# A change to a kernel

A Trainium2 kernel in raw Bass. Each change is traced through the code before it is run; then its result is given, and at the end why.

## The inputs

The reference program's inputs, by name, type and shape:

~~~text
x: float32 [2, 2048, 512]
ctx_1024: float32 [2, 77, 512]
g_xattn: float32 [1]
g_ffn: float32 [1]
L0_xattn_w_q: float32 [512, 512]
L0_xattn_w_k: float32 [512, 512]
L0_xattn_w_v: float32 [512, 512]
L0_xattn_w_o: float32 [512, 512]
L0_ffn_W_fc: float32 [2048, 512]
L0_ffn_ln_w: float32 [2048]
L0_ffn_ln_b: float32 [2048]
L0_ffn_W_proj: float32 [512, 2048]
~~~

## The kernel

This version passes the check below. Parts that the changes do not touch are left out, as marked.

~~~python
import concourse.bass as bass
from concourse import mybir
from contextlib import ExitStack
P = 128
B, T, D = 2, 2048, 512
S = 77
NH, HD = 16, 32
HF = 2048
DB = D // P
HB = HF // P
NP = T // P
HS = NH * S
NJ = -(-HS // P)
HPB = P // HD
VW = HD + 1
NCHUNK = 16
CW = 2 * HF * D // P // NCHUNK
GT = 4
NG = 2 * NP // GT
AHEAD = 3
LN_EPS = 1e-5
GAMMA_EPS = 1e-6
X_SCALE = 2.0 ** 11
W_SCALE = 2.0 ** 15
Q_SHIFT = 2.0 ** -20
P_SCALE = 2.0 ** 12
G_SCALE = 2.0 ** 6
S_SCALE = (2.0 ** 2, 2.0 ** -7)
QKV_ORDER = ((0, 0), (0, 1), (1, 0))
def heads_of(j):
    return P * j // S, min((P * j + P - 1) // S, NH - 1)
def rows_of(j):
    return min(P, HS - P * j)
SIDE = 6
LAST = 2 * SIDE
def head_at(t, r):
    return SIDE * (r // 2) + 2 * t + r % 2 if t < DB - 1 else LAST + r
def build(nc, x, ctx_t, wq_t, wk_t, wv_t, wo_t, w_ffn, lnw, lnb, gates, out):
    f32, f16, bf16 = mybir.dt.float32, mybir.dt.float16, mybir.dt.bfloat16
    ALU = mybir.AluOpType
    ACT = mybir.ActivationFunctionType
    AX = mybir.AxisListType
# ... lines 43 to 47 left out
    with keep:
        def sb(stack, name, shape, dt=f32):
            return stack.enter_context(nc.sbuf_tensor(name, shape, dt))
        def sem(name):
            return keep.enter_context(nc.semaphore(name))
# ... lines 53 to 57 left out
        ones = sb(keep, "ones", [P, P])
        thr = sb(keep, "thr", [P, 2, 2])
# ... lines 60 to 72 left out
        NT = 2 * NP
# ... lines 74 to 86 left out
        Z_BANKS = (6, 0)
# ... lines 88 to 100 left out
        def scale_x(i):
            nc.vector.wait_ge(rs_ready, i + 1)
            for s in range(2):
                nc.vector.tensor_scalar(xn[:, s, :], xs[:, ds(i, 1), s, :].rearrange("p a n -> p (a n)"),
                                        mv[:, s, 0:1], rs[:, s:s + 1], ALU.subtract, ALU.mult).then_inc(xn_ready, 1)
# ... lines 106 to 118 left out
        def scale_group(g, tiles=range(GT)):
            nc.vector.wait_ge(g_rs_ready, g)
            for tt in tiles:
                nc.vector.tensor_scalar(g_xn[:, tt, :], xs_tiles[:, ds(GT * g + tt, 1), :].rearrange("p a n -> p (a n)"),
                                        g_mv[:, tt, 0:1], g_rs[:, tt:tt + 1], ALU.subtract, ALU.mult).then_inc(g_xn_ready, 1)
# ... lines 124 to 129 left out
        with att:
# ... lines 131 to 143 left out
            psum = keep.enter_context(nc.psum_tensor("psum", [P, 8 * 512], f32))
# ... lines 145 to 152 left out
            def transpose_x(i, s, to):
                nc.tensor.wait_ge(xn_ready, 2 * i + s + 1)
                for k in range(DB):
                    last = nc.tensor.transpose(to[:, k * P:(k + 1) * P], xn[:, s, k * P:(k + 1) * P], ident[:])
                last.then_inc(xt_prod, 1)
            def project_q(i, half, par, to, turned=False):
                if turned:
                    for s in range(2):
                        nc.tensor.wait_ge(ax_turned[s], 16 * i - 16)
                else:
                    nc.tensor.wait_ge(xt_ready, 2 * i + 2)
                for t in range(2 * half, 2 * half + 2):
                    for n, (a, b) in enumerate(QKV_ORDER):
                        for k in range(DB):
                            last = nc.tensor.matmul(to[:, (t % 2) * 2 * P:(t % 2 + 1) * 2 * P],
                                                    wq[:, a, k, t * P:(t + 1) * P], xts[par][:, b, k, :],
                                                    start=(n == 0 and k == 0), stop=(n == 2 and k == DB - 1))
                last.then_inc(q_prod, 1)
            def scores(i, s, par, to):
                q = qs[par]
                nc.tensor.wait_ge(q_ready, 2 * i + 2)
                for t in range(DB - 1):
                    for n, (a, b) in enumerate(QKV_ORDER):
                        for k in range(2):
                            rows, h0 = slice(2 * HD * k, 2 * HD * (k + 1)), SIDE * k + 2 * t
                            last = nc.tensor.matmul(to[:, 512 * k + 2 * t * S:512 * k + 2 * (t + 1) * S],
                                                    q[rows, a, t, s * P:(s + 1) * P], kd[rows, b, s, h0 * S:(h0 + 2) * S],
                                                    start=(n == 0), stop=(n == 2))
                last.then_inc(sc_prod, 1)
                for n, (a, b) in enumerate(QKV_ORDER):
                    last = nc.tensor.matmul(to[:, 1024:1024 + HPB * S], q[:, a, DB - 1, s * P:(s + 1) * P],
                                            kd[:, b, s, LAST * S:HS], start=(n == 0), stop=(n == 2))
                last.then_inc(sc_prod, 1)
            def x_high(i, s, bank_):
                nc.scalar.wait_ge(xt_prod, 2 * i + s + 1)
                nc.scalar.copy(xts[i][:, 0, :, s * P:(s + 1) * P],
                               bank_[:, :].rearrange("p (k n) -> p k n", k=DB)).then_inc(xt_hi, 1)
            def x_low(i, s, bank_):
                nc.vector.wait_ge(xt_hi, 2 * i + s + 1)
                nc.vector.tensor_tensor(xts[i][:, 1, :, s * P:(s + 1) * P], bank_[:, :].rearrange("p (k n) -> p k n", k=DB),
                                        xts[i][:, 0, :, s * P:(s + 1) * P], ALU.subtract).then_inc(xt_ready, 1)
            def q_high(i, half, par, bank_):
                nc.scalar.wait_ge(q_prod, 2 * i + half + 1)
                nc.scalar.mul(qs[par][:, 0, 2 * half:2 * half + 2, :],
                              bank_[:, :].rearrange("p (t n) -> p t n", t=2), Q_SHIFT).then_inc(q_hi, 1)
            def q_low(i, half, par, bank_):
                nc.vector.wait_ge(q_hi, 2 * i + half + 1)
                nc.vector.scalar_tensor_tensor(qs[par][:, 1, 2 * half:2 * half + 2, :].rearrange("p t n -> p (t n)"),
                                               bank_[:, :], Q_SHIFT,
                                               qs[par][:, 0, 2 * half:2 * half + 2, :].rearrange("p t n -> p (t n)"),
                                               ALU.mult, ALU.subtract).then_inc(q_ready, 1)
            def scale_x_on_act(i, s):
                nc.scalar.wait_ge(shift_ready, i - AHEAD + 1)
                nc.scalar.wait_ge(ax_lo, 2 * i - 5 + s)
                nc.scalar.wait_ge(ax_turned[s], 16 * i - 32)
                again = isinstance(i, int) and i >= NP
                tile = xs[:, ds(i - NP if again else i, 1), s, :].rearrange("p a n -> p (a n)")
                full = nc.scalar.activation(xn[:, s, :], tile, ACT.Identity, bias=shift[:, s:s + 1], scale=rs[:, s:s + 1])
                if again:
                    full.then_inc(g_xn_ready, 1)
                nc.scalar.activation(axh[:, s, 0, :], tile, ACT.Identity, bias=shift[:, s:s + 1],
                                     scale=rs[:, s:s + 1]).then_inc(ax_hi, 1)
            tmp = ExitStack()
            with tmp:
# ... lines 217 to 224 left out
                KS = 256
                k_ps = psum[:, 0:DB * KS].rearrange("p (t n) -> p t n", t=DB)[:, :, 0:2 * S]
                v_ps = psum[0:S, 1024:2048].rearrange("p (b n) -> p b n", b=2)
                ROW_BANKS = (T2, Q, T1, O)
                X0_BANKS, Q0_BANKS, X1_BANKS = (T2, Q), (T1, O), (psum[:, 0:512], psum[:, 512:1024])
                NJH = NJ // 2
                TOPS = ((0, 1, Q), (3, 4, O), (1, 3, T2), (4, 5, Q))
# ... lines 232 to 242 left out
                def kd_grid(part, r):
                    rows = kd[HD * r:HD * (r + 1), part]
                    pairs = rows[:, :, 0:LAST * S].rearrange("p b (k t q s) -> p b k t q s", k=2, t=DB - 1, q=2)
                    fours = rows[:, :, LAST * S:HS].rearrange("p b (q s) -> p b q s", q=HPB)
                    return pairs[:, :, r // 2, :, r % 2, :], fours[:, :, r, :]
                def k_rows(h):
                    return ks[HD * h:HD * (h + 1)].rearrange("p t (b s) -> p b t s", b=2)
                ROWS = [(part, b, half) for part in range(2) for b in range(2) for half in range(2)]
                with nc.Block() as block:
# ... lines 252 to 281 left out
                        def rstd(i):
                            pool.wait_ge(ve_ready, i + 1)
                            g.tensor_tensor(rs[:], ve[:], neg_half[:, 0:2], ALU.pow).then_inc(rs_ready, 1)
                        def kd_low(h):
                            pool.wait_ge(kd_hi, h + 1)
                            if h:
                                pool.wait_ge(kd_lo, h)
                            (hi, hi4), (lo, lo4), k = kd_grid(0, h), kd_grid(1, h), k_rows(h)
                            for b in range(2):
                                g.tensor_tensor(lo[:, b], k[:, b, 0:DB - 1], hi[:, b], ALU.subtract)
                            g.tensor_tensor(lo4, k[:, :, DB - 1], hi4, ALU.subtract).then_inc(kd_lo, 1)
# ... lines 293 to 300 left out
                    def _(pe):
# ... lines 302 to 310 left out
                        def spread_top(n, ready, count):
                            c0, c1, bank_ = TOPS[n]
                            pe.wait_ge(ready, count)
                            for c in range(c0, c1):
                                last = mm(bank_[0:1, P * (c - c0):P * (c - c0 + 1)], mx[:, c:c + 1], ident[:],
                                          start=True, stop=True)
                            last.then_inc(mx_row, 1)
                            pe.wait_ge(top_found, n + 1)
                            mm(bank_[:, 2 * P:2 * P + c1 - c0], ones[0:1, :], tops[0:1, c0:c1],
                               start=True, stop=True).then_inc(top_spread, 1)
                        def project_v(b):
                            for k in range(DB):
                                last = mm(v_ps[:, b, :], cx[:, k, b * S:(b + 1) * S], wv_r[:, k, :],
                                          start=(k == 0), stop=(k == DB - 1))
                            last.then_inc(v_prod, 1)
# ... lines 326 to 340 left out
                        pe.wait_ge(spread_made, 1)
                        pe.wait_ge(q_ready, 2)
                        for n, (part, b, half) in enumerate(ROWS):
                            pe.wait_ge(*((vs_hi, 1) if part == 0 else (vs_lo, 1)))
# ... lines 345 to 388 left out
                    def _(dve):
                        v = nc.vector
                        def find_top(n):
                            c0, c1, bank_ = TOPS[n]
                            dve.wait_ge(mx_row, n + 1)
                            v.tensor_reduce(tops[0:1, c0:c1], bank_[0:1, 0:P * (c1 - c0)].rearrange("p (c k) -> p c k", k=P),
                                            AX.X, ALU.max).then_inc(top_found, 1)
                        def scale_of(n, seq):
                            c0, c1, bank_ = TOPS[n]
                            dve.wait_ge(top_spread, n + 1)
                            v.tensor_scalar(big[:, c0:c1], bank_[:, 2 * P:2 * P + c1 - c0], 1e-30, None, ALU.max).then_inc(seq, 1)
                            dve.wait_ge(seq, 1)
                            v.reciprocal(inv[:, c0:c1], big[:, c0:c1]).then_inc(seq, 1)
                            dve.wait_ge(seq, 2)
                            return v.tensor_scalar(sc[:, c0:c1], inv[:, c0:c1], W_SCALE, None, ALU.mult)
                        def w_low(w, raw, k, scale):
                            return v.scalar_tensor_tensor(w[:, 1, k], raw[:, k], scale, w[:, 0, k], ALU.mult, ALU.subtract)
                        def max_of(c, values):
                            return v.tensor_reduce(mx[0:values.shape[0], c:c + 1], values, AX.XY, ALU.max, apply_absolute_value=True)
# ... lines 408 to 437 left out
                        dve.wait_ge(s_small, 48)
                        v.tensor_reduce(mx[:, 2:3], lnw_s[:], AX.X, ALU.max, apply_absolute_value=True).then_inc(max_o, 1)
                        dve.wait_ge(s_x1, 16)
                        norm_x(1)
# ... lines 442 to 467 left out
                        v.tensor_tensor(prod[:, 0:1], big[:, 0:1], big[:, 3:4], ALU.mult)
                        v.tensor_tensor(prod[:, 1:2], big[:, 1:2], big[:, 4:5], ALU.mult).then_inc(pseq, 1)
                        dve.wait_ge(pseq, 1)
                        v.tensor_scalar(esc[:], prod[:, 0:1], HD ** -0.5 / (X_SCALE * W_SCALE * Q_SHIFT * W_SCALE), None, ALU.mult)
                        v.tensor_scalar(osc[:], prod[:, 1:2], th[:, 0:1], 1.0 / (W_SCALE * W_SCALE), ALU.mult, ALU.mult)
            run = ExitStack()
            with run:
                pr = sb(run, "pr", [P, 2, NJ * P])
                mxs = sb(run, "mxs", [P, 2, NH])
                pt = sb(run, "pt", [P, 2, 2, NJ * P], f16)
                rc = sb(run, "rc", [P, 2, NH])
                o = sb(run, "o", [P, 2, D])
                ot = sb(run, "ot", [P, 2, 2, DB, P], f16)
                wc = [sb(run, f"wc{k}", [P, CW]) for k in range(2)]
                wf = wt[:].rearrange("p k n -> p (k n)").bitcast(f32).rearrange("p (k a n) -> p k a n", k=4, a=2)
                asum = sb(run, "asum", [P, 8])
                gelu_pad = sb(run, "gelu_pad", [P, 1])
                asum2 = sb(run, "asum2", [P, 2])
                PW = 4
                wb = sb(run, "wb", [P, 2, CW], f16)
                branch = sb(run, "branch", [P, 2, D])
                CHUNKS = (0, 0, 0, 1, 2, 1, 1, 2, 1, 1, 2, 1, 1, 2, 1, 0)
                def chunks_of(n):
                    chunks = range(sum(CHUNKS[0:n // 2]), sum(CHUNKS[0:n // 2 + 1]))
                    return chunks[n % 2:n % 2 + 1]
                PT_BLOCKS = ((0, 4), (4, 8), (8, NJ))
                P_BANKS = (T0, T1, T2)
                V_BANKS = (T0, T1)
                V_BOTH = psum[:, 3 * 512:5 * 512].rearrange("p (a c) -> p a c", a=2)[:, :, 0:8 * VW].rearrange(
                    "p a (h c) -> p a h c", h=8)
                OT_LAST, O_LAST = sc_ps[:, 512:1024], sc_ps[:, 1024:1536]
                NL = 2 * NP - 1
                TURNS = 3
                (maxd, shifted,
                 expd, pt_prod, pt_hi, pt_ready, pv_prod, rcp, normed, ot_prod, ot_hi, ot_ready, o_prod, x_done, x_added,
                 wo_hi, wo_lo, abs_done, asum_done, g_prod, tseq, thr_made, w_cmp, w_done, pr_zero) = (sem("a_" + n) for n in (
                    "maxima", "scores_shifted", "exp_done", "pt_product", "pt_hi", "pt_ready",
                    "pv_product", "rcp_done", "o_normed", "ot_product", "ot_hi", "ot_ready", "o_product", "x_done", "x_added",
                    "wo_hi", "wo_lo", "abs_done", "abs_sums_added", "gamma_product", "threshold_seq", "thresholds_made", "w_compared", "w_done", "pr_zeroed"))
                oh_hi, oh_lo = sem("a_o_halves_hi"), sem("a_o_halves_lo")
                o_turned = [sem("a_o_turned0"), sem("a_o_turned1")]
                w_in, wf_in = ([sem(f"a_{n}{k}") for k in range(2)] for n in ("w_in", "wf_in"))
                with nc.Block() as block:
                    @block.sync
                    def _(sp):
                        def load_x(i):
                            sp.dma_start(xs[:, i:i + 1], x_v[:, i:i + 1]).then_inc(x_in, 16)
                        def load_sum(c):
                            if c == 1:
                                sp.wait_ge(wo_lo, 1)
                            if c >= 2:
                                sp.wait_ge(abs_done, c - 1)
                            sp.dma_start(wf[:, 2 + c % 2], w_ffn[2 * c:2 * c + 2].rearrange("c p n -> p c n")).then_inc(wf_in[c % 2], 16)
                        def load_chunk(c):
                            if c >= 2:
                                sp.wait_ge(w_done, c - 1)
                            sp.dma_start(wc[c % 2][:], w_ffn[c:c + 1].rearrange("c p n -> p (c n)")).then_inc(w_in[c % 2], 16)
                        def turn_x(i, s):
                            sp.wait_ge(ax_lo, 2 * (i - 2) + s + 1)
                            if i < NP:
                                sp.wait_ge(q_prod, 2 * i - 2)
                                to = xts[i % 2][:, :, :, s * P:(s + 1) * P]
                            else:
                                sp.wait_ge(q_prod, 2 * NP)
                                to = g_xt[:, :, :, (2 * (i - NP) + s) * P:(2 * (i - NP) + s + 1) * P]
                            sp.dma_start_transpose(to.rearrange("p a k n -> p (a k) n"),
                                                   axh[:, s].rearrange("p a n -> p (a n)")).then_inc(ax_turned[s], 16)
                        load_sum(0)
                        load_chunk(0)
                        load_chunk(1)
                        def turn_o(n):
                            s = n % 2
                            sp.wait_ge(oh_lo, n + 1)
                            if n >= 2:
                                sp.wait_ge(o_prod, n - 1)
                            sp.dma_start_transpose(ot[:, s].rearrange("p a k n -> p (a k) n"),
                                                   oh[:, s].rearrange("p a n -> p (a n)")).then_inc(o_turned[s], 16)
                        for i in range(NP):
                            if i:
                                turn_o(2 * i - 2)
                            turn_x(i + 2, 0)
                            if i < PW:
                                load_sum(2 * i + 1)
                            if i + 5 < NP:
                                sp.wait_ge(x_in, 16 * i + 48)
                                load_x(i + 5)
                            if i:
                                for c in range(sum(CHUNKS[0:i - 1]), sum(CHUNKS[0:i])):
                                    if c + 2 < NCHUNK:
                                        load_chunk(c + 2)
                                turn_o(2 * i - 1)
# ... lines 559 to 562 left out
                    def _(pool):
                        g = nc.gpsimd
                        def rstd(i):
                            pool.wait_ge(aseq, 2 * i + 2)
                            pool.wait_ge(ax_hi, 2 * i - 4)
                            g.tensor_scalar(less_mean[:], mv[:, :, 0], -1.0, None, ALU.mult)
                            g.tensor_scalar(ve[:], mv[:, :, 1], LN_EPS, X_SCALE ** -2, ALU.add, ALU.mult).then_inc(ve_ready, 1)
                            pool.wait_ge(ve_ready, i + 1)
                            g.tensor_tensor(rs[:], ve[:], neg_half[:, 0:2], ALU.pow).then_inc(rs_ready, 1)
                            pool.wait_ge(rs_ready, i + 1)
                            g.tensor_tensor(shift[:], less_mean[:], rs[:], ALU.mult).then_inc(shift_ready, 1)
                        def x_low(i, s):
                            pool.wait_ge(ax_hi, 2 * i - 4 + s + 1)
                            g.tensor_tensor(axh[:, s, 1, :], xn[:, s, :], axh[:, s, 0, :], ALU.subtract).then_inc(ax_lo, 1)
                        def o_low(n):
                            pool.wait_ge(oh_hi, n + 1)
                            g.tensor_tensor(oh[:, n % 2, 1], o[:, n % 2], oh[:, n % 2, 0], ALU.subtract).then_inc(oh_lo, 1)
                        def add_branch(n):
                            pool.wait_ge(x_done, n + 1)
                            tile = xs[:, n // 2, n % 2, :]
                            g.tensor_tensor(tile, tile, branch[:, n % 2, :], ALU.add).then_inc(x_added, 1)
                        def group_rstd(n):
                            pool.wait_ge(g_ve_ready, n)
                            g.tensor_tensor(g_rs[:], g_ve[:], neg_half[:, 0:GT], ALU.pow).then_inc(g_rs_ready, 1)
                        def weights_below(c):
                            w = c // 8
                            pool.wait_ge(w_in[c % 2], 16 * (c // 2) + 16)
                            if c % 8 == 0:
                                pool.wait_ge(thr_made, w + 1)
                            if c >= 2:
                                pool.wait_ge(w_done, c - 1)
                            g.tensor_scalar(wb[:, c % 2], wc[c % 2][:], thr[:, 1, w:w + 1], None, ALU.is_lt).then_inc(w_cmp, 1)
                        def weight_pieces():
                            g.tensor_scalar(wsc[:], lnw_s[:], inv[:, 2:3], G_SCALE, ALU.mult, ALU.mult).then_inc(fseq, 1)
# ... lines 597 to 628 left out
                    def _(pe):
                        mm = nc.tensor.matmul
                        def transpose_p(n, s):
                            pe.wait_ge(expd, n + 1)
                            if not (isinstance(n, int) and n == 0):
                                pe.wait_ge(normed, n)
                            for c, (j0, j1) in enumerate(PT_BLOCKS):
                                for j in range(j0, j1):
                                    last = nc.tensor.transpose(P_BANKS[c][:, (j - j0) * P:(j - j0 + 1) * P],
                                                               pr[:, s, P * j:P * (j + 1)], ident[:])
                                last.then_inc(pt_prod, 1)
# ... lines 640 to 656 left out
                        def transpose_o(n, s, to):
                            pe.wait_ge(normed, n + 1)
                            if to is O:
                                pe.wait_ge(x_done, n)
                            for k in range(DB):
                                last = nc.tensor.transpose(to[:, k * P:(k + 1) * P], o[:, s, k * P:(k + 1) * P], ident[:])
                            last.then_inc(ot_prod, 1)
                        def project_o(n, s, to=O, products=range(3), pair=None):
                            if pair is None:
                                pe.wait_ge(ot_ready, n - NL + 2)
                            else:
                                pe.wait_ge(o_turned[s], 16 * pair + 16)
                                if not (isinstance(n, int) and n == 0):
                                    pe.wait_ge(x_done, n)
                            for m in products:
                                a, b = QKV_ORDER[m]
                                for k in range(DB):
                                    last = mm(to[:, :], ot[:, s, a, k, :], wo[:, b, k, :],
                                              start=(m == 0 and k == 0), stop=(m == 2 and k == DB - 1))
                            if 2 in products:
                                last.then_inc(o_prod, 1)
                        def first_up(h):
                            for s in range(2):
                                pe.wait_ge(ax_turned[s], 16 * NP)
                            pe.wait_ge(w_done, NCHUNK // 2)
                            to = psum[:, 512 * Z_BANKS[h]:512 * (Z_BANKS[h] + 1)]
                            for k in range(DB):
                                for a in range(2):
                                    last = mm(to, wfc[:, k, h * P:(h + 1) * P], g_xt[:, a, k, :],
                                              start=(k == 0 and a == 0), stop=(k == DB - 1 and a == 1))
                            last.then_inc(z_prod, 1)
                        def gamma_sums(w):
                            pe.wait_ge(asum_done, w + 1)
                            mm(Q[:, 0:1], ones[:], asum2[:, w:w + 1], start=True, stop=True).then_inc(g_prod, 1)
                        def half(i, s, par, n=None, gamma=None):
                            n = 2 * i + s
                            known = n if isinstance(n, int) else 4
                            if known:
                                pe.wait_ge(shifted, n)
                                scores(i, s, par, sc_ps)
                            if gamma is not None:
                                pe.wait_ge(q_ready, n + 2)
                                gamma_sums(gamma)
                            if known >= 1:
                                transpose_p(n - 1, 1 - s)
                            pe.wait_ge(q_ready, n + 2)
                            if gamma is not None:
                                pe.wait_ge(thr_made, gamma + 1)
                            project_q(i + 1, s, 1 - par, Q, turned=(known >= 2))
                            if known == 3:
                                pe.wait_ge(wo_lo, 1)
                            if known >= 3:
                                project_o(n - 3, 1 - s, pair=i - 2 + s)
                            if known >= 1:
                                weigh_v(n - 1, 1 - s)
                        def last_half(s):
                            n = NL - 1 + s
                            pe.wait_ge(shifted, n)
                            scores(NP - 1, s, 1, sc_ps)
                            transpose_p(n - 1, 1 - s)
                            project_o(n - 3, 1 - s, pair=NP - 3 + s)
                            weigh_v(n - 1, 1 - s)
                        pe.wait_ge(pr_zero, 1)
                        for i in range(PW + 1):
                            half(i, 0, i % 2)
                            half(i, 1, i % 2, gamma={PW // 2: 0, PW: 1}.get(i))
                        with pe.Fori(0, TURNS) as m:
                            for k in range(2):
                                for s in range(2):
                                    half(2 * m + PW + 1 + k, s, (PW + 1 + k) % 2)
                        for i in range(PW + 1 + 2 * TURNS, NP - 1):
                            half(i, 0, i % 2)
                            half(i, 1, i % 2)
                        last_half(0)
                        last_half(1)
                        project_o(NL - 2, 1, pair=NP - 2)
                        transpose_p(NL, 1)
                        transpose_o(NL - 1, 0, O)
                        pe.wait_ge(q_ready, 2 * NP)
                        first_up(0)
                        weigh_v(NL, 1)
# ... lines 738 to 743 left out
                    def _(act):
                        a = nc.scalar
                        def exp(n, s):
                            act.wait_ge(shifted, n + 1)
                            a.activation(pr[:, s, 0:HS], pr[:, s, 0:HS], ACT.Exp, scale=esc[:]).then_inc(expd, 1)
                        def p_high(n, s):
                            for c, (j0, j1) in enumerate(PT_BLOCKS):
                                act.wait_ge(pt_prod, 3 * n + c + 1)
                                a.mul(pt[:, s, 0, P * j0:P * j1], P_BANKS[c][:, 0:P * (j1 - j0)], P_SCALE).then_inc(pt_hi, 1)
                        def o_high(n, s, pair, known):
                            act.wait_ge(normed, n + 1)
                            if known >= 2:
                                act.wait_ge(o_turned[s], 16 * pair)
                            a.copy(oh[:, s, 0], o[:, s]).then_inc(oh_hi, 1)
                        def o_high_last(n, s, at):
                            act.wait_ge(ot_prod, n - NL + 2)
                            a.copy(ot[:, s, 0].rearrange("p k n -> p (k n)"), at[:, :]).then_inc(ot_hi, 1)
                        def o_out(n, s, known):
                            act.wait_ge(o_prod, n + 1)
                            if known >= 2:
                                act.wait_ge(x_added, n - 1)
                            a.activation(branch[:, s, :], O[:, :], ACT.Copy, scale=osc[:]).then_inc(x_done, 1)
                        def abs_sum(c):
                            act.wait_ge(wf_in[c % 2], 16 * (c // 2) + 16)
                            a.activation(wf[:, 2 + c % 2], wf[:, 2 + c % 2], ACT.Abs, accum_out=asum[:, c:c + 1]).then_inc(abs_done, 1)
                        def half(i, s, par, sums=False):
                            n = 2 * i + s
                            known = n if isinstance(n, int) else 8
                            if known >= 2:
                                o_high(n - 2, s, i - 1, known - 2)
                            if known >= 1:
                                p_high(n - 1, 1 - s)
                            exp(n, s)
                            q_high(i + 1, s, 1 - par, Q)
                            if known:
                                scale_x_on_act(i + AHEAD - 1 + s, 1 - s)
                            if known >= 3:
                                o_out(n - 3, 1 - s, known - 3)
                            if sums:
                                abs_sum(n)
                        def last_half(s):
                            n = NL - 1 + s
                            o_high(n - 2, s, NP - 2, n - 2)
                            p_high(n - 1, 1 - s)
                            exp(n, s)
                            if s == 0:
                                scale_x_on_act(NP + 1, 1)
                            o_out(n - 3, 1 - s, n - 3)
# ... lines 792 to 812 left out
                    def _(dve):
# ... lines 814 to 830 left out
                        def p_low(n, s):
                            for c, (j0, j1) in enumerate(PT_BLOCKS):
                                dve.wait_ge(pt_hi, 3 * n + c + 1)
                                v.scalar_tensor_tensor(pt[:, s, 1, P * j0:P * j1], P_BANKS[c][:, 0:P * (j1 - j0)], P_SCALE,
                                                       pt[:, s, 0, P * j0:P * j1], ALU.mult, ALU.subtract).then_inc(pt_ready, 1)
                        def norm_o(n, s):
                            dve.wait_ge(pv_prod, n + 1)
                            sums, values = V_BOTH[:, :, :, HD], V_BOTH[:, :, :, 0:HD]
                            v.reciprocal(rc[:, s, :].rearrange("p (a h) -> p a h", a=2), sums).then_inc(rcp, 1)
                            dve.wait_ge(rcp, n + 1)
                            v.tensor_tensor(o[:, s, :].rearrange("p (a h c) -> p a h c", a=2, h=8), values,
                                            rc[:, s, :].rearrange("p (a h) -> p a h", a=2).unsqueeze(3).broadcast_to([P, 2, 8, HD]),
                                            ALU.mult).then_inc(normed, 1)
                        def o_low_last(n, s, at):
                            dve.wait_ge(ot_hi, n - NL + 2)
                            v.tensor_tensor(ot[:, s, 1].rearrange("p k n -> p (k n)"), at[:, :],
                                            ot[:, s, 0].rearrange("p k n -> p (k n)"), ALU.subtract).then_inc(ot_ready, 1)
                        def ternarize(c):
                            w = c // 8
                            dve.wait_ge(w_cmp, c + 1)
                            v.scalar_tensor_tensor(wt[:, c, :], wc[c % 2][:], thr[:, 0, w:w + 1], wb[:, c % 2],
                                                   ALU.is_gt, ALU.subtract).then_inc(w_done, 1)
                        def add_branch(n, s, at):
                            dve.wait_ge(o_prod, n + 1)
                            tile = xs[:, n // 2, s, :]
                            v.scalar_tensor_tensor(tile, at[:, :], osc[:], tile, ALU.mult, ALU.add).then_inc(x_done, 1)
                        def add_sums(w):
                            dve.wait_ge(abs_done, PW * (w + 1))
                            v.tensor_reduce(asum2[:, w:w + 1], asum[:, PW * w:PW * (w + 1)], AX.X, ALU.add).then_inc(asum_done, 1)
                        def thresholds(w):
                            dve.wait_ge(g_prod, w + 1)
                            v.tensor_scalar(thr[:, 0, w:w + 1], Q[:, 0:1], 1.0 / (HF * D), GAMMA_EPS, ALU.mult, ALU.add).then_inc(tseq, 1)
                            dve.wait_ge(tseq, 2 * w + 1)
                            v.tensor_scalar(thr[:, 1, w:w + 1], thr[:, 0, w:w + 1], -0.5, None, ALU.mult).then_inc(tseq, 1)
                            dve.wait_ge(tseq, 2 * w + 2)
                            v.tensor_scalar(thr[:, 0, w:w + 1], thr[:, 1, w:w + 1], -1.0, None, ALU.mult).then_inc(thr_made, 1)
                        def stats_ahead(i, s):
                            j = i + AHEAD
                            again = isinstance(i, int) and j >= NP
                            if again:
                                dve.wait_ge(x_added, 2 * (j - NP) + s + 1)
                            elif s == 0:
                                dve.wait_ge(x_in, 16 * i + 32)
                            last = v.bn_stats(st[:, s, :], xs[:, ds(j - NP if again else j, 1), s, :].rearrange("p a n -> p (a n)"))
                            if s:
                                last.then_inc(aseq, 1)
                                dve.wait_ge(shift_ready, i)
                                dve.wait_ge(aseq, 2 * j + 1)
                                v.memset(pad[:], 0.0)
                                for k in range(2):
                                    last = v.bn_aggr(mv[:, k, :], st[:, k, :])
                                last.then_inc(aseq, 1)
                        def half(i, s, par, stats, gamma=None):
                            n = 2 * i + s
                            known = n if isinstance(n, int) else 4
                            if gamma is not None:
                                add_sums(gamma)
                            shift_scores(n, s)
                            if gamma is not None:
                                thresholds(gamma)
                            if not known:
                                dve.wait_ge(x_in, 32)
                                norm_x(AHEAD, for_pool=True)
                                dve.wait_ge(aseq, 2 * AHEAD + 2)
                            if known >= 1:
                                p_low(n - 1, 1 - s)
                            q_low(i + 1, s, 1 - par, Q)
                            if stats:
                                stats(i + 1, s)
                            if known >= 1:
                                for c in chunks_of(n - 1):
                                    ternarize(c)
                            if known >= 1:
                                norm_o(n - 1, 1 - s)
                        def last_half(s):
                            n = NL - 1 + s
                            shift_scores(n, s)
                            p_low(n - 1, 1 - s)
                            norm_o(n - 1, 1 - s)
# ... lines 910 to 928 left out
        with ffn:
            GR = 8
            NZ = 2
            DQ = HB // GT
            LEAD = 6
            NORM_AT = 4
# ... lines 935 to 964 left out
            def in_pairs(eng, group, last):
                with eng.Fori(0, last // 2) as m:
                    group(2 * m + 1, 1)
                    group(2 * m + 2, 0)
            with nc.Block() as block:
                @block.sync
                def _(sp):
                    def turn(g, tt):
                        n = GT * (g - 1) + tt + 1
                        if tt == 0 and g > 1:
                            sp.wait_ge(z_prod, HB * (g - 1))
                        sp.wait_ge(xh_ready, n)
                        sp.dma_start_transpose(g_xts[g % 2][:, 0, :, tt * P:(tt + 1) * P], xh[:, 0, tt % 2, :]).then_inc(x_turned[tt % 2], 16)
                        sp.wait_ge(xl_ready, n)
                        sp.dma_start_transpose(g_xts[g % 2][:, 1, :, tt * P:(tt + 1) * P], xh[:, 1, tt % 2, :]).then_inc(x_turned[tt % 2], 16)
                    def store(g, tt):
                        sp.wait_ge(ob_ready, GT * g + tt + 1)
                        sp.dma_start(out_v[:, 2 * g + tt // 2:2 * g + tt // 2 + 1, tt % 2, :],
                                     ob[:, tt % 2:tt % 2 + 1, :]).then_inc(stored[tt % 2], 16)
# ... lines 984 to 989 left out
                    for tt in range(GT):
                        sp.wait_ge(ob_ready, GT * (NG - 1) + tt + 1)
                        sp.dma_start(out_v[:, NP - 2 + tt // 2:NP - 1 + tt // 2, tt % 2, :], t1[:, tt:tt + 1, :]).then_inc(last_stored, 16)
                    for k in range(2):
                        sp.wait_ge(stored[k], 16 * (NT - GT) // 2)
                    sp.wait_ge(last_stored, 16 * GT)
                @block.gpsimd
                def _(pool):
# ... lines 998 to 1004 left out
                    def rstd(g):
                        pool.wait_ge(g_ve_ready, g)
                        g_.tensor_tensor(g_rs[:], g_ve[:], neg_half[:, 0:GT], ALU.pow).then_inc(g_rs_ready, 1)
                    def bias(g, tt):
                        if tt == 0:
                            pool.wait_ge(c_done, 1)
                            pool.wait_ge(g_xn_ready, GT * g + GT)
                        tile = xs_tiles[:, ds(GT * g + tt, 1), :].rearrange("p a n -> p (a n)")
                        g_.tensor_tensor(tile, tile, cb[:], ALU.add).then_inc(x_biased, 1)
                    def group(g, norm_ahead=True):
                        for h in range(HB):
                            if norm_ahead and h == NORM_AT + GT:
                                rstd(g + 2)
                            if 8 <= h < 8 + GT:
                                bias(g, h - 8)
                        pool.wait_ge(ge_ready, g + 1)
                        g_.tensor_tensor(grs[:], ge[:], neg_half[:, 0:GT], ALU.pow).then_inc(grs_ready, 1)
# ... lines 1022 to 1026 left out
                def _(pe):
                    mm = nc.tensor.matmul
                    def up(g, par, h, first):
                        if not (first and h < NZ):
                            pe.wait_ge(gelu_done, HB * g + h - NZ + 1)
                        for k in range(DB):
                            for a in range(2):
                                last = mm(Z[h % NZ][:, :], wfc[:, k, h * P:(h + 1) * P], g_xts[par][:, a, k, :],
                                          start=(k == 0 and a == 0), stop=(k == DB - 1 and a == 1))
                        last.then_inc(z_prod, 1)
                    def down(g, q, tt, first):
                        if q == 0 and not first:
                            pe.wait_ge(r_read, GT * g + tt - GT + 1)
                        if tt == 0:
                            pe.wait_ge(gw_ready, HB * g + DQ * (q + 1))
                        for h in range(DQ * q, DQ * (q + 1)):
                            for a in range(2):
                                last = mm(R[tt][:, :], gw[:, a, h, tt * P:(tt + 1) * P], wpr[:, h, :],
                                          start=(h == 0 and a == 0), stop=(h == HB - 1 and a == 1))
                        if q == HB // DQ - 1:
                            last.then_inc(r_prod, 1)
                    def token_sums(g, first):
                        pe.wait_ge(sums_lo, 2 * g + 2)
                        if first:
                            pe.wait_ge(c_done, 1)
                        else:
                            pe.wait_ge(sums_out, g)
                        for k in range(2):
                            for tt in range(GT):
                                for a in range(2):
                                    last = mm(SB[:, k * GT + tt:k * GT + tt + 1], s12_half[:, a, k, tt * P:(tt + 1) * P], ones_h[:],
                                              start=(a == 0), stop=(a == 1))
                        last.then_inc(st_prod, 1)
                    def column_sums():
                        pe.wait_ge(pieces, 1)
                        for h in range(HB):
                            last = mm(XB[0:6, :], parts[:, h, :], wpr[:, h, :], start=(h == 0), stop=(h == HB - 1))
                        last.then_inc(c6, 1)
                    def spread_sums():
                        pe.wait_ge(c6_out, 1)
                        pe.wait_ge(picked, 2)
                        mm(SB[:, :], pick[:, 0, :], colsum, start=True, stop=True)
                        mm(XB[:, :], pick[:, 1, :], colsum, start=True, stop=True).then_inc(cwb, 1)
                    def group(g, par, first=False):
                        if first:
                            column_sums()
# ... lines 1073 to 1090 left out
                def _(act):
                    a_ = nc.scalar
                    def x_high(g, tt, first):
                        act.wait_ge(g_xn_ready, GT * g + tt + 1)
                        if not (first and tt < 2):
                            act.wait_ge(x_turned[tt % 2], 16 * GT * (g - 1) + 32 * (tt // 2))
                        a_.copy(xh[:, 0, tt % 2, :], g_xn[:, tt, :]).then_inc(xh_ready, 1)
                    def gelu(g, h, first):
                        act.wait_ge(z_prod, HB * g + h + 1)
                        if not (first and h < GR):
                            act.wait_ge(s1_done, HB * g + h - GR + 1)
                        a_.activation(gf[:, h % GR], Z[h % NZ][:, :], ACT.Gelu, scale=1.0 / X_SCALE).then_inc(gelu_done, 1)
                    def weigh_high(g, h, first):
                        act.wait_ge(gelu_done, HB * g + h + 1)
                        if h == 0 and not first:
                            act.wait_ge(r_prod, GT * g)
                        a_.activation(gw[:, 0, h, :], gf[:, h % GR], ACT.Copy, scale=wsc[:, h:h + 1]).then_inc(gw_hi, 1)
                    def square(g, h, first):
                        if not (first and h < 4):
                            act.wait_ge(s2_done, HB * g + h - 3)
                        a_.activation(sq[:, h % 4], gf[:, h % GR], ACT.Square).then_inc(sq_done, 1)
                    def sum_high(g, k, first):
                        act.wait_ge((s1_done, s2_done)[k], HB * g + HB)
                        if k == 0 and not first:
                            act.wait_ge(st_prod, g)
                        a_.mul(s12_half[:, 0, k, :], s12[:, k, :], S_SCALE[k]).then_inc(sums_hi, 1)
                    def group(g, par, first=False, final=False):
                        for h in range(HB):
                            gelu(g, h, first)
                            weigh_high(g, h, first)
                            square(g, h, first)
                            if not final and h in (9, 11, 13, 15):
                                x_high(g + 1, (h - 9) // 2, first)
                        sum_high(g, 0, first)
                        sum_high(g, 1, first)
# ... lines 1126 to 1129 left out
                def _(dve):
                    v = nc.vector
                    def x_low(g, tt):
                        dve.wait_ge(xh_ready, GT * (g - 1) + tt + 1)
                        v.tensor_tensor(xh[:, 1, tt % 2, :], g_xn[:, tt, :], xh[:, 0, tt % 2, :], ALU.subtract).then_inc(xl_ready, 1)
                    def weigh_low(g, h):
                        dve.wait_ge(gw_hi, HB * g + h + 1)
                        v.scalar_tensor_tensor(gw[:, 1, h, :], gf[:, h % GR], wsc[:, h:h + 1], gw[:, 0, h, :],
                                               ALU.mult, ALU.subtract).then_inc(gw_ready, 1)
                    def add_sum(g, h):
                        if h == 1:
                            v.tensor_tensor(s12[:, 0], gf[:, 0], gf[:, 1], ALU.add).then_inc(s1_done, 2)
                        elif h:
                            dve.wait_ge(s1_done, HB * g + h)
                            v.tensor_tensor(s12[:, 0], s12[:, 0], gf[:, h % GR], ALU.add).then_inc(s1_done, 1)
                    def add_square(g, h):
                        dve.wait_ge(sq_done, HB * g + h + 1)
                        if h == 1:
                            v.tensor_tensor(s12[:, 1], sq[:, 0], sq[:, 1], ALU.add).then_inc(s2_done, 2)
                        elif h:
                            dve.wait_ge(s2_done, HB * g + h)
                            v.tensor_tensor(s12[:, 1], s12[:, 1], sq[:, h % 4], ALU.add).then_inc(s2_done, 1)
                    def sum_low(g, k):
                        dve.wait_ge(sums_hi, 2 * g + k + 1)
                        v.scalar_tensor_tensor(s12_half[:, 1, k, :], s12[:, k, :], S_SCALE[k], s12_half[:, 0, k, :],
                                               ALU.mult, ALU.subtract).then_inc(sums_lo, 1)
                    def moments(g):
                        sum_low(g, 0)
                        sum_low(g, 1)
                        dve.wait_ge(st_prod, g + 1)
                        v.tensor_scalar(negm[:], SB[:, 0:GT], -1.0 / (HF * S_SCALE[0]), None, ALU.mult).then_inc(sseq, 1)
                        dve.wait_ge(sseq, 2 * g + 1)
                        v.tensor_tensor(m2[:], negm[:], negm[:], ALU.mult).then_inc(sseq, 1)
                        dve.wait_ge(sseq, 2 * g + 2)
                        v.scalar_tensor_tensor(ge[:], SB[:, GT:2 * GT], 1.0 / (HF * S_SCALE[1]), m2[:], ALU.mult, ALU.subtract).then_inc(sums_out, 1)
                        dve.wait_ge(sums_out, g + 1)
                        v.tensor_scalar(ge[:], ge[:], 0.0, LN_EPS, ALU.max, ALU.add).then_inc(ge_ready, 1)
                    def take_out(g, tt):
                        dve.wait_ge(r_prod, GT * g + tt + 1)
                        v.scalar_tensor_tensor(t1[:, tt, :], cw[:], negm[:, tt:tt + 1], R[tt][:, :], ALU.mult, ALU.add).then_inc(r_read, 1)
                    def final_scale(g):
                        dve.wait_ge(grs_ready, g + 1)
                        v.tensor_scalar(gr[:], grs[:], fsc[:], None, ALU.mult).then_inc(fin, 1)
                    def finish(g, tt, first):
                        n = GT * g + tt
                        if tt == 0:
                            dve.wait_ge(fin, g + 1)
                            dve.wait_ge(r_read, GT * g + GT)
                        dve.wait_ge(x_biased, n + 1)
                        if not (first and tt < 2):
                            dve.wait_ge(stored[tt % 2], 16 * (2 * g + tt // 2))
                        v.scalar_tensor_tensor(ob[:, tt % 2, :], t1[:, tt, :], gr[:, tt:tt + 1],
                                               xs_tiles[:, ds(n, 1), :].rearrange("p a n -> p (a n)"), ALU.mult, ALU.add).then_inc(ob_ready, 1)
                    def finish_in_place(g, tt):
                        n = GT * g + tt
                        if tt == 0:
                            dve.wait_ge(fin, g + 1)
                        dve.wait_ge(r_read, n + 1)
                        dve.wait_ge(x_biased, n + 1)
                        v.scalar_tensor_tensor(t1[:, tt, :], t1[:, tt, :], gr[:, tt:tt + 1],
                                               xs_tiles[:, ds(n, 1), :].rearrange("p a n -> p (a n)"), ALU.mult, ALU.add).then_inc(ob_ready, 1)
                    def group(g, par, first=False, second=False, final=False, norm_ahead=True):
                        for h in range(HB):
                            weigh_low(g, h)
# ... lines 1194 to 1203 left out
                            if first and h == 4:
                                dve.wait_ge(cwb, 1)
                                v.tensor_copy(cw[:], SB[:, :])
                                v.tensor_scalar(cb[:], XB[:, :], th[:, 1:2], None, ALU.mult).then_inc(c_done, 1)
                            if norm_ahead and NORM_AT <= h < NORM_AT + GT:
                                norm_group(g + 2, (h - NORM_AT,), rest=(h == NORM_AT + GT - 1))
# ... lines 1210 to 1237 left out
def kernel(**inputs):
# ... lines 1239 to 1241 left out
    def a(name):
        return np.asarray(inputs[name])
    def turned(name):
        return np.ascontiguousarray(a(name).T)
    heads = [head_at(t, r) for t in range(DB) for r in range(HPB)]
    def by_block(w):
        return np.ascontiguousarray(w.reshape(D, NH, HD)[:, heads].reshape(D, D))
# ... lines 1249 to 1261 left out
    args = [nc.dram_tensor(n, v.shape, mybir.dt.from_np(v.dtype), kind="ExternalInput").ap() for n, v in arrays.items()]
    out = nc.dram_tensor("out", (B, T, D), mybir.dt.float32, kind="ExternalOutput").ap()
# ... lines 1264 to 1267 left out
~~~

## The check

Each version is built for the chip and then run in the instruction-level simulator with its race detector on. The run must end, and the outputs must be finite and agree with the reference within bounds. A version can fail by a data race, a semaphore race, a deadlock, NaN or inf, wrong values, a read of memory that it has not written, or a refusal by the build. The simulator fills memory that was never written with NaN and refuses most reads of bytes that still belong to an earlier tile.

## Change 1, to the kernel above

~~~diff
--- before.py
+++ after.py
@@ -492,6 +492,7 @@
                     return chunks[n % 2:n % 2 + 1]
                 PT_BLOCKS = ((0, 4), (4, 8), (8, NJ))
                 P_BANKS = (T0, T1, T2)
+                SPREAD = T2[:, 384:385]
                 V_BANKS = (T0, T1)
                 V_BOTH = psum[:, 3 * 512:5 * 512].rearrange("p (a c) -> p a c", a=2)[:, :, 0:8 * VW].rearrange(
                     "p a (h c) -> p a h c", h=8)
@@ -528,7 +529,7 @@
                                 sp.wait_ge(q_prod, 2 * i - 2)
                                 to = xts[i % 2][:, :, :, s * P:(s + 1) * P]
                             else:
-                                sp.wait_ge(q_prod, 2 * NP)
+                                sp.wait_ge(q_prod, 2 * NP - 2)
                                 to = g_xt[:, :, :, (2 * (i - NP) + s) * P:(2 * (i - NP) + s + 1) * P]
                             sp.dma_start_transpose(to.rearrange("p a k n -> p (a k) n"),
                                                    axh[:, s].rearrange("p a n -> p (a n)")).then_inc(ax_turned[s], 16)
@@ -687,7 +688,7 @@
                             last.then_inc(z_prod, 1)
                         def gamma_sums(w):
                             pe.wait_ge(asum_done, w + 1)
-                            mm(Q[:, 0:1], ones[:], asum2[:, w:w + 1], start=True, stop=True).then_inc(g_prod, 1)
+                            mm(SPREAD, ones[:], asum2[:, w:w + 1], start=True, stop=True).then_inc(g_prod, 1)
                         def half(i, s, par, n=None, gamma=None):
                             n = 2 * i + s
                             known = n if isinstance(n, int) else 4
@@ -695,13 +696,10 @@
                                 pe.wait_ge(shifted, n)
                                 scores(i, s, par, sc_ps)
                             if gamma is not None:
-                                pe.wait_ge(q_ready, n + 2)
                                 gamma_sums(gamma)
                             if known >= 1:
                                 transpose_p(n - 1, 1 - s)
                             pe.wait_ge(q_ready, n + 2)
-                            if gamma is not None:
-                                pe.wait_ge(thr_made, gamma + 1)
                             project_q(i + 1, s, 1 - par, Q, turned=(known >= 2))
                             if known == 3:
                                 pe.wait_ge(wo_lo, 1)
@@ -859,7 +857,7 @@
                             v.tensor_reduce(asum2[:, w:w + 1], asum[:, PW * w:PW * (w + 1)], AX.X, ALU.add).then_inc(asum_done, 1)
                         def thresholds(w):
                             dve.wait_ge(g_prod, w + 1)
-                            v.tensor_scalar(thr[:, 0, w:w + 1], Q[:, 0:1], 1.0 / (HF * D), GAMMA_EPS, ALU.mult, ALU.add).then_inc(tseq, 1)
+                            v.tensor_scalar(thr[:, 0, w:w + 1], SPREAD, 1.0 / (HF * D), GAMMA_EPS, ALU.mult, ALU.add).then_inc(tseq, 1)
                             dve.wait_ge(tseq, 2 * w + 1)
                             v.tensor_scalar(thr[:, 1, w:w + 1], thr[:, 0, w:w + 1], -0.5, None, ALU.mult).then_inc(tseq, 1)
                             dve.wait_ge(tseq, 2 * w + 2)
~~~

### Trace

1. The hunks.
 - Hunk 1 adds `SPREAD = T2[:, 384:385]`, one fp32 column of bank `T2`.
 - Hunk 2 lowers the wait of `turn_x` for `i >= NP` from `q_prod` 2·NP to 2·NP − 2, ahead of a write to `g_xt`.
 - Hunk 3 moves the matmul of `gamma_sums` from `Q[:, 0:1]` to `SPREAD`.
 - Hunk 4 removes from the PE `half` the extra `q_ready` wait before `gamma_sums` and the `thr_made` wait before `project_q`.
 - Hunk 5 makes the first read in `thresholds` come from `SPREAD`.

2. Do the bytes of `SPREAD` overlap the other tenant of `T2`? HS = 16·77 = 1232, so NJ = 10. `PT_BLOCKS[2]` is (8, 10) and fills columns 0:256 of `P_BANKS[2]`, which is `T2`. Column 384 lies outside, so no value is overwritten. `gamma_sums` is a single matmul with `start=True`; it clears flag bits but not data, and the transposes accumulate nothing. The operands are legal: PE writes fp32 PSUM, and DVE reads one PSUM input. `asum2` is written by `add_sums` before `asum_done`.

3. Is the matmul into `T2` ordered after the earlier readers of that bank? The call `half(i, 1, ..., gamma=...)` happens at i=2 (n=5, w=0) and i=4 (n=9, w=1). Take n=5. The earlier contents are `transpose_p(3)`, read by ACT `p_high(3)` and DVE `p_low(3)`. `p_low` waits `pt_hi`, so the ACT read precedes it. On DVE, `add_sums(0)` follows `p_low(3)` and `norm_o(3)` in queue order. `norm_o(3)` waits `pv_prod` 4, the product of `weigh_v(3)`, whose own waits are left out. PE then waits `asum_done` 1, which comes from that later DVE instruction on a strict FIFO queue. No fault is shown on this side.

4. Is the DVE read of `SPREAD` ordered before the next PE write of `T2`? PE at n=5 now issues:
 - `scores(2, 1)`;
 - `gamma_sums(0)`, with `g_prod` becoming 1;
 - `transpose_p(4, 0)`.

 The waits of `transpose_p(4, 0)` are `pe.wait_ge(expd, 5)` and `pe.wait_ge(normed, 4)`. `expd` 5 comes from ACT `exp(4)`. `normed` 4 comes from `norm_o(3)` in DVE's half 4. Neither depends on anything in DVE's half 5 after `add_sums`.

 DVE at n=5 issues `add_sums(0)`, `shift_scores(5)`, then `thresholds(0)`, whose first instruction reads `SPREAD` after `g_prod` 1. The body of `shift_scores` is left out, but it stands between `add_sums` and the read. PE needs only `asum_done` from that stretch. So eight transposes into `T0` and `T1`, then two into `T2[:, 0:256]`, can run while DVE is still in `shift_scores` or reading `T2[:, 384:385]`.

5. Does any later wait close it? `pe.wait_ge(thr_made, gamma + 1)` is removed, and it stood after `transpose_p` anyway, where it protected `Q`. The remaining `pe.wait_ge(q_ready, n + 2)` also follows the transposes. Nothing orders the read against them.

6. Do disjoint columns make that harmless? The Trainium skill's PSUM page says a TensorE write and a VectorE read of one bank and quadrant collide even at disjoint columns: the hardware does not arbitrate and the reader mostly gets wrong data. Both accesses span all 128 partitions, so every quadrant is shared. In the old code the sum had `Q` to itself between `q_ready` and `thr_made`.

7. Is there a second pair? ACT `p_high(4)` reads `T2` after `pt_prod` 15, which depends on PE and ACT alone. DVE `thresholds(0)` reads `T2` independently. Reads against reads in one bank also collide by the same page, so this pair is unordered too. At n=9 both pairs recur with `expd` 9, `normed` 8 and `g_prod` 2.

8. Does removing the `Q` waits break `Q`? `project_q` still waits `q_ready` n+2 before it overwrites `Q`, and `thresholds` no longer reads `Q`. That part closes.

9. Hunk 2: `q_prod` 2·NP − 2 = 30 means `project_q(14)` is done while `project_q(15)` may still be reading `xts[1]` and `wq`. Whether `g_xt` shares bytes with either is in left-out lines, so this stays open. The `ax_turned` count holds: tile 16 reaches `ax_lo` only after `scale_x_on_act` saw `16 * i - 32`, so its increments cannot stand in for tile 15's.

10. No deadlock appears, since only waits were removed or lowered. Ranking: the unordered PE transpose into `T2` against the DVE read of `SPREAD` comes first, at n=5; the ACT/DVE read pair follows; the `g_xt` question is only possible and much later. The forecast is a PSUM bank conflict reported as a data race.

Verdict before the run: it fails with a data race (chance of passing: 6 in 100).

### Result

The version failed with a data race.

~~~text
PsumBankConflict: PSUM bank conflict (core 0): DVE READ(psum) and the earlier PE WRITE(psum) both use PSUM bank 5, partitions 0-31, and nothing orders them: the earlier instruction is PE instruction #670 and engine DVE is only synchronized with PE instructions through #660.
Prior Instruction I-1701 :  PE Matmult out=[dt.float32@psum_set+2688:[[4096, 128], [1, 128]]] in=[dt.float32@ident_set:[[128, 128], [1, 128]], dt.float32@pr_set+1152:[[2560, 128], [1, 128]]] start_tensor_calc=True stop_tensor_calc=True is_transpose=True tile_size=(128, 128) tile_position=(0, 0)  update:S[a_pt_product]++1
Current Instruction I-4736 : DVE TensorScalarPtr wait:S[a_gamma_product]>=1 out=[dt.float32@thr_set:[[4, 128], [1, 1]]] in=[dt.float32@psum_set+2944:[[4096, 128], [1, 1]], 0.00000095367431640625, 0.000001] op0=AluOpType.mult reverse0=False op1=AluOpType.add reverse1=False apply_transpose=False is_tensor_scalar_addr=False is_scalar_tensor_tensor=False is_tensor_tensor_scan=False negate_second_output=False  update:S[a_threshold_seq]++1
~~~

## Trying a fix

Steps 4 and 5 found this fault. The PE transpose I-1701 writes psum+2688 in bank 5, `T2`, while I-4736 reads `SPREAD` at psum+2944 after `a_gamma_product` 1; DVE is synchronized with PE only through #660, not #670. A repair can put `thr_made` ahead of `transpose_p`.

~~~diff
--- before.py
+++ after.py
@@ -698,4 +698,5 @@
                             if gamma is not None:
                                 gamma_sums(gamma)
+                                pe.wait_ge(thr_made, gamma + 1)
                             if known >= 1:
                                 transpose_p(n - 1, 1 - s)
~~~

The wait puts the DVE read of `SPREAD` before every transpose into `T2`, for both gammas, and so before the ACT read that follows `pt_prod`. The scores that `shift_scores` likely needs are issued before the wait, so a deadlock is unlikely. The main risk is the lowered `q_prod` wait: if `g_xt` shares bytes with `wq`, or with what `project_q(15)` still reads, a second race that the first one hid will show. Chance of passing: 60 in 100.

The patched version passed the check.

The pass confirms that `thr_made` ahead of `transpose_p` cures this conflict; the patched version was not run on a chip. The forecast's "every transpose into `T2`" holds only for those after `gamma_sums`. The wait also holds back blocks 0 and 1, in `T0` and `T1`; by the code, a wait inside the loop before block 2 would order the same accesses, but that version was not run. The lowered `q_prod` wait was not tested alone; the forecast guessed at what `g_xt` shares, and at `shift_scores`.

## Why change 1 failed

The deciding rule is on the Trainium skill's PSUM page: accesses by different engines to one bank and quadrant need an order between them, whatever the columns. In the passing kernel the sum sat in `Q`, between the `q_ready` wait and the `thr_made` wait ahead of `project_q`.

A chip would be harmed if the two overlap: the page gives `PSUM_COLLISION` and mostly wrong data for the reader. Overlap on a chip was not run.

The trace in hindsight. Step 7's clause that `pt_prod` 15 "depends on PE and ACT alone" is false: `transpose_p(4, 0)` waits for `normed` 4, and `gamma_sums(0)` ahead of it on PE waits for `asum_done` 1, both from DVE. Its conclusion stands, because neither comes from `thresholds(0)`. Step 4 decided the case, with step 6 supplying the bank rule. Step 3 cites the unprinted `weigh_v`, but its order needs only `p_low(3)` ahead of `add_sums(0)` on DVE. Step 4 placed the unprinted `shift_scores` in the delay, though the missing order does not depend on its body.

Step 7's second pair, the ACT read of `T2` against the DVE read, is not named by the message. The patched version orders it as well: `p_high(4)` waits for `pt_prod` from transposes that now follow `thr_made`.

Step 9's doubt remains in the patched version, which leaves the wait at 2·NP − 2. The pass settles it for the checker only.

To carry over. When a small result is moved into unused columns of a shared PSUM bank, check that its write and its read are each ordered against the accesses that other engines make to the same bank and quadrant, before and after; disjoint columns protect nothing there.
